# A change to a kernel

A Trainium2 kernel in raw Bass. Each change is traced through the code before it is run; then its result is given, and at the end why.

## The inputs

From the reference program:

~~~python
kernel_name = 'mk_flamingo_gated_d1_seqx_r8_3f3221'
~~~

The reference program's inputs, by name, type and shape:

~~~text
x: float32 [8, 256, 256]
ctx_2048: float32 [8, 1601, 256]
g_xattn: float32 [1]
g_ffn: float32 [1]
L0_xattn_ln_w: float32 [256]
L0_xattn_ln_b: float32 [256]
L0_xattn_wq: float32 [2048, 256]
L0_xattn_wq_scale: float32 []
L0_xattn_q_in_scale: float32 [256]
L0_xattn_wqx: float32 [2048, 256]
L0_xattn_wqx_scale: float32 []
L0_xattn_qx_in_scale: float32 [256]
L0_xattn_wk: float32 [1024, 256]
L0_xattn_wk_scale: float32 []
L0_xattn_k_in_scale: float32 [256]
L0_xattn_wv: float32 [1024, 256]
L0_xattn_wv_scale: float32 []
L0_xattn_v_in_scale: float32 [256]
L0_xattn_w_kv_x: float32 [2048, 256]
L0_xattn_qln_w: float32 [128]
L0_xattn_qln_b: float32 [128]
L0_xattn_kln_w: float32 [128]
L0_xattn_kln_b: float32 [128]
L0_xattn_qxln_w: float32 [128]
L0_xattn_qxln_b: float32 [128]
L0_xattn_kxln_w: float32 [128]
L0_xattn_kxln_b: float32 [128]
L0_xattn_wproj: float32 [256, 4096]
L0_xattn_proj_w_scale: float32 []
L0_xattn_proj_in_scale: float32 []
L0_xattn_proj_smooth: float32 [4096]
L0_ffn_router_w: float32 [8, 256]
L0_ffn_gate_up_proj: float32 [8, 256, 1024]
L0_ffn_down_proj: float32 [8, 512, 256]
L0_ffn_shared_gate_w: float32 [256, 512]
L0_ffn_shared_up_w: float32 [256, 512]
L0_ffn_shared_down_w: float32 [512, 256]
~~~

## The kernel

This version passes the check below. Parts that the changes do not touch are left out, as marked.

~~~python
from contextlib import ExitStack
import concourse.bass as bass
from concourse import mybir
ALU = mybir.AluOpType
ACT = mybir.ActivationFunctionType
AX_X = mybir.AxisListType.X
AX_XY = mybir.AxisListType.XY
F32 = mybir.dt.float32
F16 = mybir.dt.float16
BF16 = mybir.dt.bfloat16
U16 = mybir.dt.uint16
I32 = mybir.dt.int32
P = 128
B, S, H = 8, 256, 256
SC = 1601
G, HPG, D = 8, 2, 128
CK = H // P
ST = S // P
CT = (SC + P - 1) // P
LAST = SC - (CT - 1) * P
NT = ST + CT
Q = HPG * S
GW = 2 * HPG * D + 2 * D
QW = HPG * D + 2 * HPG
EW = QW + D
RW = 2 * EW
VW = D + 1
LEVER = 64.0
SLICES = (0, D, EW, EW + D, QW)
TURNED = (0, 1, 4, 2, 3)
SCALE = float(D) ** -0.5
EPS = 1e-5
FP8_MAX = 448.0
E, I = 8, 512
# ... lines 35 to 43 stand in the diff
ROW_JOBS = G * (PREP_JOBS + 1) + 4
KV_TILES = [(2 * j, 2) for j in range(CT // 2)] + [(CT - 1, 1)]
KT_TILES = [(0, 8), (8, 5)]
MX_STARTS = [0, 400, 800, SC - 401]
MX_W = 401
def rows_of(t):
    return LAST if t == CT - 1 else P
def body_jobs(attend, prep, ot, phase_a, pj):
    steps = []
    for k in range(NT):
        names = [n for n in STEP_JOBS.get(k, []) if (ot if n == "OT" else prep)]
# ... lines 55 to 60 left out
class Jobs:
    def __init__(self, half, const):
        self.half, self.const = half, const
    def slot(self):
        return self.const % 2
    def released_before(self):
        return self.half + self.const // 2
    def ready(self):
        return self.half * 2 + (self.const + 1)
    def back(self, n):
        return Jobs(self.half, self.const - n)
    def step(self):
        self.const += 1
def plan(engine, fori):
# ... lines 75 to 79 left out
    def rest(b, last):
        half = b * (ROW_JOBS // 2)
# ... lines 82 to 88 left out
    with fori(0, B - 1) as b:
        half, n = rest(b, False)
        engine.body(b + 1, 0, Jobs(half, n), pj=True)
    half, n = rest(B - 1, True)
    engine.tail(B - 1, Jobs(half, n - PREP_JOBS))
NEWTON = 3
RSQRT_STEPS = 1 + 3 * NEWTON
def rsqrt(nc, out, v, t, wait):
    yield wait(nc.vector.tensor_scalar(out.bitcast(I32), v.bitcast(I32), -0.5, float(0x5F3759DF), ALU.mult, ALU.add))
    for _ in range(NEWTON):
        yield wait(nc.vector.tensor_tensor(t, out, out, ALU.mult))
        yield wait(nc.vector.scalar_tensor_tensor(out=t, in0=t, scalar=-0.5, in1=v, op0=ALU.mult, op1=ALU.mult))
        yield wait(nc.vector.scalar_tensor_tensor(out=out, in0=t, scalar=1.5, in1=out, op0=ALU.add, op1=ALU.mult))
MOMENT_STEPS = 4 + RSQRT_STEPS
def moments(nc, stats, n, mean, rstd, tmp, eps, wait):
    me, mo, ve, vo = (stats[:, :, i] for i in (1, 4, 2, 5))
    nc.vector.tensor_tensor(tmp[0], me, mo, ALU.add)
    nc.vector.tensor_tensor(tmp[1], me, mo, ALU.subtract)
    yield wait(nc.vector.tensor_tensor(tmp[2], ve, vo, ALU.add))
    nc.vector.tensor_scalar(mean, tmp[0], 0.5, None, ALU.mult)
    yield wait(nc.vector.scalar_tensor_tensor(out=tmp[3], in0=tmp[1], scalar=0.25, in1=tmp[1], op0=ALU.mult, op1=ALU.mult))
    yield wait(nc.vector.scalar_tensor_tensor(out=tmp[3], in0=tmp[2], scalar=1.0 / n, in1=tmp[3], op0=ALU.mult, op1=ALU.add))
    yield wait(nc.vector.tensor_tensor(tmp[3], tmp[3], eps, ALU.add))
    yield from rsqrt(nc, rstd, tmp[3], tmp[2], wait)
def attention_block(nc, a, x1_dram, inv_smooth, slots):
    with ExitStack() as ctx:
        def sb(name, shape, dt):
            return ctx.enter_context(nc.sbuf_tensor(name, shape, dt))
        def sem(name):
            return ctx.enter_context(nc.semaphore(name))
# ... lines 119 to 125 left out
        cols = sb("cols", [P, 32], F32)
# ... lines 127 to 129 left out
        eps_w = sb("eps_w", [P, 10 + CT], F32)
# ... lines 131 to 151 left out
        eps_step = sem("eps_step")
# ... lines 153 to 169 left out
        with nc.sbuf_tensor("w_stage", [P, 4, WC], F32) as w_stage, \
# ... lines 171 to 181 left out
            def _(sp):
# ... lines 183 to 186 left out
                for src, dst in ((a["cols"], cols[:, 0:COL["coef"]]),
# ... lines 188 to 191 left out
                    sp.dma_start(dst, src).then_inc(small_loaded, 16)
                for n, (src, hi, lo) in enumerate(loads):
                    if n >= 4:
                        sp.wait_ge(w_part, n - 3)
                    sp.dma_start(w_stage[:, n % 4, 0:src.shape[1]], src).then_inc(w_loaded[n % 4], 16)
                sp.wait_ge(inv_stored, 16)
            @block.scalar
            def _(act):
                seen = 0
                for n, (src, hi, lo) in enumerate(loads):
# ... lines 202 to 205 left out
                    nc.scalar.activation(hi, w_stage[:, n % 4, :], ACT.Copy).then_inc(w_hi, 1)
# ... lines 207 to 209 left out
            def _(dve):
# ... lines 211 to 222 left out
                nc.vector.tensor_tensor(shift[:], shift[:], key_bias[:], ALU.subtract).then_inc(rows_made, 1)
                dve.wait_ge(rows_made, 2)
                nc.vector.tensor_reduce(key_mean[:], key_row[:, 0], AX_X, ALU.add)
                nc.vector.tensor_reduce(key_bias[:], key_row[:, 1], AX_X, ALU.add)
                seen_hi = 0
                def key_columns(i):
                    c, n = loads[pieces[i]][1]
                    dve.wait_ge(key_prod, i + 1)
                    nc.vector.tensor_reduce(key_col[:, i % 2].rearrange("p g s h -> p (g s h)"),
                                            key_part[:, i % 2].rearrange("p g s h d -> p (g s h) d"), AX_X, ALU.add).then_inc(key_sum, 1)
# ... lines 233 to 236 left out
                    nc.vector.tensor_tensor(self_cols(c, n, low), key_col[:, i % 2], self_cols(c, n, top), ALU.subtract)\
                        .then_inc(key_sum, 1)
                for n, (src, hi, lo) in enumerate(loads):
                    dve.wait_ge(w_loaded[n % 4], 16 * (n // 4 + 1))
                    if n in pieces:
                        c, k = hi
                        nc.vector.tensor_copy(self_cols(c, k, slice(0, HPG * D)), staged(n, c, slice(0, HPG * D))).then_inc(w_cast, 1)
                        nc.vector.tensor_copy(self_cols(c, k, slice(QW, EW)), staged(n, c, slice(HPG * D, GW // 2))).then_inc(w_part, 1)
                        if pieces.index(n):
                            key_columns(pieces.index(n) - 1)
                    elif lo is None:
                        nc.vector.tensor_copy(hi, w_stage[:, n % 4, :]).then_inc(w_part, 1)
                    else:
                        seen_hi += 1
                        k_cols = w_stage[:, n % 4, :].rearrange("p (g s n) -> p g s n", s=2, n=D)[:, :, 0, :]
                        nc.vector.tensor_reduce(w_mean[:, 0, :], k_cols, AX_X, ALU.add).then_inc(w_center_step, 1)
# ... lines 253 to 255 left out
                        nc.vector.tensor_tensor(k_cols, k_cols, w_mean[:, 1, :].unsqueeze(2).to_broadcast([P, G, D]), ALU.subtract)\
                            .then_inc(w_centered, 1)
                        dve.wait_ge(w_hi, seen_hi)
                        nc.vector.tensor_tensor(lo, w_stage[:, n % 4, :], hi, ALU.subtract).then_inc(w_part, 1)
                key_columns(len(pieces) - 1)
                nc.vector.reciprocal(inv_scale[:], scale_in[:])
# ... lines 262 to 272 stand in the diff
            @block.gpsimd
            def _(pool):
                nc.gpsimd.memset(ident32[:], 0.0).then_inc(zeroed, 1)
                pool.wait_ge(zeroed, 1)
                nc.gpsimd.affine_select(out=ident32[:], in_=ident32[:], compare_op=ALU.not_equal, fill=1.0, base=0,
# ... lines 278 to 282 left out
                for i, n in enumerate(pieces):
# ... lines 284 to 287 left out
                    for g in range(WG):
                        row = (k * WG + g) * 2 * EW
                        last = nc.gpsimd.tensor_tensor(
# ... lines 291 to 293 left out
                            key_row[:, 0].unsqueeze(2).to_broadcast([P, 2, HPG, D]), ALU.mult)
# ... lines 295 to 315 left out
        raw_self = sb("raw_self", [P, ST, RW], F32)
        bent = sb("bent", [P, ST, 4, D], F32)
        keyed = sb("keyed", [P, 2, ST, 4], F32)
        raw_k = sb("raw_k", [P, CT, D], F32)
        stats = sb("stats", [P, 10 + CT, 6], F32)
        st_a = sb("st_a", [P, 10 + CT], F32)
# ... lines 322 to 327 stand in the diff
        selfT_hi = sb("selfT_hi", [P, 2, 5, S], F16)
        selfT_lo = sb("selfT_lo", [P, 2, 5, S], F16)
        kxT_hi = sb("kxT_hi", [P, 2, SC], F16)
        kxT_lo = sb("kxT_lo", [P, 2, SC], F16)
# ... lines 332 to 348 left out
        x1_stored = sem("x1_stored")
        x_step = sem("x_step")
        xq_hi_done = sem("xq_hi_done")
        ctx_hi_done = sem("ctx_hi_done")
# ... lines 353 to 360 stand in the diff
        kxT_hi_done = sem("kxT_hi_done")
        keyed_step = sem("keyed_step")
        keyed_done = sem("keyed_done")
# ... lines 364 to 380 left out
        rq_done = sem("rq_done")
        init_done = sem("init_done")
        blank = v_lo[:, 1].rearrange("p t n -> p (t n)").bitcast(F32)[:, 0:H]
# ... lines 384 to 389 stand in the diff
            return slot_free[jobs.slot()], jobs.released_before() + 1
        def parity_of(g, parity):
            return g % 2 if parity is None else parity
        class Body:
            def index(self, b, g, parity, pair):
                self.b, self.g = b, g
                self.at = b * G + g if not isinstance(b, int) or b >= 0 else None
                self.pr = b * G + g + 1 if self.at is not None else 0
                self.ap = parity_of(g, parity)
                self.pp = 1 - self.ap
                self.pair = b * (G // 2) + (g // 2 if pair is None else pair)
        def order(steps, attend, phase_a):
            if attend or not phase_a:
                return steps
            return [sum(ROUND_JOBS.values(), [])] + [[n for n in names if n[:2] != "XA"] for names in steps]
        class PE(Body):
            def __init__(self, pe):
                self.pe, self.seen = pe, {}
            def start(self, jobs):
                if not (isinstance(jobs.half, int) and jobs.released_before() == 0):
                    self.pe.wait_ge(slot_free[jobs.slot()], jobs.released_before())
                return work[:, jobs.slot(), :]
            def job(self, name, jobs):
# ... lines 413 to 415 left out
                if kind == "XA":
                    pe.wait_ge(rq_done, (self.b + 1) * ST + ST)
                    wb = w[:, 0:512].bitcast(BF16).rearrange("p (n s) -> p n s", s=S)
                    for st in range(ST):
                        for n in range(4):
                            o = slice((j * 4 + n) * P, (j * 4 + n + 1) * P)
                            last = nc.tensor.transpose(wb[:, n, st * P:(st + 1) * P], rq[:, st, o], identb[:])
                elif kind == "SP":
                    if j == 0 and self.new_row:
                        pe.wait_ge(*self.seen["XA1"])
                    for to, n, t, at in ((0, QW, 0, 0), (QW, D, 1, QW), (512, QW, 3, EW), (512 + QW, D, 2, EW + QW)):
                        for i in range(2 * CK):
                            src = (xq_hi, xq_lo)[i % 2]
# ... lines 429 to 431 left out
                elif kind == "KV":
                    pe.wait_ge(ctx_split, (self.row + 1) * CK)
                    t0, n = KV_TILES[j]
# ... lines 435 to 442 left out
                elif kind == "ST":
                    pe.wait_ge(self_norm[j], self.pr + 1)
                    pe.wait_ge(keyed_done, self.pr + 1)
                    for i, s in enumerate(TURNED):
                        last = nc.tensor.transpose(w[:, i * P:(i + 1) * P], raw_self[:, j, SLICES[s]:SLICES[s] + D], ident32[:])
                elif kind == "KT":
                    t0, n = KT_TILES[j]
                    pe.wait_ge(k_norm, self.pr * 2 + (j + 1))
# ... lines 451 to 453 left out
                elif kind == "MX":
                    if j == 0:
                        pe.wait_ge(kxT_hi_done, self.pr * 2 + 2)
# ... lines 457 to 460 left out
                elif kind == "MS":
                    if j == 0:
                        pe.wait_ge(selfT_hi_done, self.pr * ST + 2)
# ... lines 464 to 466 left out
                elif kind in ("NS", "NC"):
                    context = int(kind == "NC")
                    pe.wait_ge(mx_step, self.pr * 2 + (1 + context))
# ... lines 470 to 486 left out
            def scores(self, k, ahead=0):
# ... lines 488 to 492 left out
                if k == 0:
                    pe.wait_ge(*self.seen["ST1"])
# ... lines 495 to 530 left out
            def body(self, b, g, jobs, attend=True, prep=True, ot=True, phase_a=False, new_row=False, pj=False, parity=None, pair=None):
# ... lines 532 to 538 left out
                for k, names in enumerate(steps):
                    if attend and k + LEAD < NT:
                        self.scores(k + LEAD)
                    if prep and k + LEAD >= NT and len(steps) == NT:
# ... lines 543 to 550 left out
            def tail(self, b, jobs):
                self.ot = b * G + G
                for name in ("OT", "PJ0", "PJ1"):
                    self.job(name, jobs)
        class ACTE(Body):
            def __init__(self, act):
                self.act = act
            def job(self, name, jobs):
# ... lines 559 to 564 left out
                if kind == "XA":
                    wb = w[:, 0:512].bitcast(BF16).rearrange("p (n s) -> p n s", s=S)
                    for i in range(4):
                        n = j * 4 + i
                        last = nc.scalar.activation(xq_hi[:, n // CK, n % CK, :], wb[:, i, :], ACT.Copy, scale=col("in_scale", n))
                    last.then_inc(xq_hi_done, 1)
                elif kind == "SP":
                    nc.scalar.activation(raw_self[:, j, :].rearrange("p (s n) -> p s n", n=EW),
                                         w.rearrange("p (s n) -> p s n", n=512)[:, :, 0:EW], ACT.Copy)
                    nc.scalar.activation(v_hi[:, pp, j, 0:D], w[:, 512 + QW:512 + EW], ACT.Copy, scale=col("wv_s"))\
                        .then_inc(vself_hi_done, 1)
                elif kind == "KV":
                    t0, n = KV_TILES[j]
                    r = rows_of(t0)
# ... lines 579 to 593 stand in the diff
                        nc.scalar.activation(selfT_hi[:, pp, o:o + n, tokens],
                                             w[:, o * P:(o + n) * P].rearrange("p (h s) -> p h s", s=P),
                                             ACT.Identity, bias=shift[:, by:by + 1])
                    nc.scalar.activation(selfT_hi[:, pp, 2, tokens], w[:, 2 * P:3 * P], ACT.Copy).then_inc(selfT_hi_done, 1)
                elif kind == "KT":
                    c0 = KT_TILES[j][0] * P
                    n = min(SC - c0, KT_TILES[j][1] * P)
                    nc.scalar.activation(kxT_hi[:, pp, c0:c0 + n], w[:, 0:n], ACT.Copy).then_inc(kxT_hi_done, 1)
                elif kind in ("NS", "NC"):
                    at = 3 if kind == "NC" else 0
                    nc.scalar.activation(selfT_lo[0:1, pp, at:at + HPG, :].rearrange("p h s -> p (h s)"), w[0:1, 0:Q], ACT.Copy,
                                         scale=1.0 / LEVER).then_inc(free, 1)
                elif kind == "OT":
# ... lines 607 to 615 left out
            def exp(self, k, ahead=0):
                act, a_ = self.act, (self.pr if ahead else self.at)
# ... lines 618 to 623 left out
                nc.scalar.activation(p_f[0:r, k % RING, :], s, ACT.Exp, scale=SCALE)
                nc.scalar.activation(p_hi[0:r, k % RING, :], s, ACT.Exp, scale=SCALE).then_inc(exp_done, 1)
            def body(self, b, g, jobs, attend=True, prep=True, ot=True, phase_a=False, new_row=False, pj=False, parity=None, pair=None):
                self.index(b, g, parity, pair)
                self.cat_g = G - 1 if pj else g - 1
                steps = order(body_jobs(attend, prep, ot, phase_a, pj), attend, phase_a)
# ... lines 630 to 632 left out
                for k, names in enumerate(steps):
                    if attend and k + 1 < NT:
                        self.exp(k + 1)
                    if attend and prep and k + 1 == NT:
# ... lines 637 to 639 left out
                    if attend and phase_a and k in CTX_HI_STEPS:
                        self.split_ctx(CTX_HI_STEPS.index(k))
                if not attend:
                    self.exp(0, 1)
            def tail(self, b, jobs):
                self.cat_g = G - 1
                self.job("OT", jobs)
# ... lines 647 to 656 stand in the diff
            def magnitudes(self, y, wait):
                wait(nc.vector.tensor_scalar(y, y, FP8_MAX, -FP8_MAX, ALU.min, ALU.max))
                wait(nc.vector.tensor_scalar(q_mag[:].bitcast(U16), y.bitcast(U16), 0x7F80, 0x0040,
                                             ALU.bitwise_and, ALU.bitwise_or))
                return nc.vector.tensor_scalar(q_mag[:], q_mag[:], 1.5 * 2.0 ** -6, 2.0 ** 20, ALU.max, ALU.mult)
            def norm_tokens(self):
                dve, base = self.dve, (self.b + 1) * X_STEPS
                dve.wait_ge(x_loaded, (self.b + 1) * 16 + 16)
                n = [0]
                def wait(ins):
                    n[0] += 1
                    ins.then_inc(x_step, 1)
                    dve.wait_ge(x_step, base + n[0])
                for rnd in range(2):
                    for st in range(ST):
                        last = nc.vector.bn_stats(x_stats[:, st, :], xt[:, st, :])
                    wait(last)
                    for i, _ in enumerate(moments(nc, x_stats[:], H, x_mean[:], x_rstd[:], [x_tmp[:, i] for i in range(4)],
                                                  eps_x[:], wait)):
                        if i % 5 == 4:
                            yield
                    for st in range(ST):
                        last = nc.vector.tensor_scalar(xt[:, st, :], xt[:, st, :], x_mean[:, st:st + 1], x_rstd[:, st:st + 1],
                                                       ALU.subtract, ALU.mult)
                    wait(last)
                    yield
                wait(nc.vector.tensor_tensor(xt[:], xt[:], lnw_bc[:].unsqueeze(1).to_broadcast([P, ST, H]), ALU.mult))
                yield
                wait(nc.vector.tensor_tensor(xt[:], xt[:], lnb_bc[:].unsqueeze(1).to_broadcast([P, ST, H]), ALU.add))
                for st in range(ST):
                    yield
                    wait(nc.vector.tensor_tensor(rq[:, st, :].rearrange("p (t n) -> p t n", t=4),
                                                 xt[:, st, :].unsqueeze(1).to_broadcast([P, 4, H]), inv_scale[:], ALU.mult))
                assert n[0] == X_STEPS
            def token_magnitudes(self, st):
                dve, base, n = self.dve, (self.b + 1) * (2 * ST) + 2 * st, [0]
                if not (isinstance(self.b, int) and self.b < 0 and st == 0):
                    dve.wait_ge(rq_done, (self.b + 1) * ST + st)
                if self.at is not None and st == 0:
                    dve.wait_ge(ro_done, self.at)
                def wait(ins):
                    n[0] += 1
                    ins.then_inc(rq_step, 1)
                    dve.wait_ge(rq_step, base + n[0])
                self.magnitudes(rq[:, st, :], wait).then_inc(rq_mag, 1)
            def job(self, name, jobs):
# ... lines 703 to 706 left out
                if kind == "XA":
                    wb = w[:, 0:512].bitcast(BF16).rearrange("p (n s) -> p n s", s=S)
                    dve.wait_ge(xq_hi_done, (self.b + 1) * 2 + (j + 1))
                    for i in range(4):
                        n = j * 4 + i
                        last = nc.vector.scalar_tensor_tensor(
                            out=xq_lo[:, n // CK, n % CK, :], in0=wb[:, i, :], scalar=col("in_scale", n),
                            in1=xq_hi[:, n // CK, n % CK, :], op0=ALU.mult, op1=ALU.subtract)
                    last.then_inc(free, 1)
                elif kind == "SP":
                    dve.wait_ge(vself_hi_done, self.pr * ST + j + 1)
                    nc.vector.scalar_tensor_tensor(out=v_lo[:, pp, j, :], in0=w[:, 512 + QW:512 + EW], scalar=col("wv_s"),
# ... lines 719 to 724 stand in the diff
                    dve.wait_ge(kv_evac, self.pr * len(KV_TILES) + (j + 1))
                    o = w[0:r, 0:n * 2 * D].rearrange("p (t n) -> p t n", n=2 * D)
                    nc.vector.tensor_tensor(v_lo[0:r, pp, ST + t0:ST + t0 + n, :], o[:, :, D:2 * D],
                                            v_hi[0:r, pp, ST + t0:ST + t0 + n, 0:D], ALU.subtract).then_inc(free, 1)
# ... lines 729 to 741 stand in the diff
                    nc.vector.tensor_tensor(selfT_lo[:, pp, 2, tokens], w[:, 2 * P:3 * P], selfT_hi[:, pp, 2, tokens], ALU.subtract)
                    for o, n, by in ((0, 2, 0), (3, 2, 1)):
                        last = nc.vector.scalar_tensor_tensor(
                            out=selfT_lo[:, pp, o:o + n, tokens], in0=w[:, o * P:(o + n) * P].rearrange("p (h s) -> p h s", s=P),
                            scalar=shift[:, by:by + 1], in1=selfT_hi[:, pp, o:o + n, tokens], op0=ALU.add, op1=ALU.subtract)
                    last.then_inc(free, 1)
                elif kind == "KT":
                    c0 = KT_TILES[j][0] * P
                    n = min(SC - c0, KT_TILES[j][1] * P)
                    dve.wait_ge(kxT_hi_done, self.pr * 2 + (j + 1))
                    nc.vector.tensor_tensor(kxT_lo[:, pp, c0:c0 + n], w[:, 0:n], kxT_hi[:, pp, c0:c0 + n], ALU.subtract)\
# ... lines 753 to 766 left out
                elif kind == "PJ":
                    dve.wait_ge(work_ready, jobs.ready())
                    if j == 0:
                        dve.wait_ge(xres_loaded, self.pj * 16 + 16)
# ... lines 771 to 807 stand in the diff
                nc.vector.tensor_tensor(mx[:, 0, 4:8], mx[:, 0, 4:8], mx[:, 1, 4:8], ALU.max).then_inc(mx_done, 1)
                dve.wait_ge(mx_done, self.pr + 1)
                nc.vector.tensor_scalar(mx_neg[:, 4:8], mx[:, 0, 4:8], -1.0, None, ALU.mult).then_inc(mx_step, 1)
            def low(self, k, ahead=0):
                r = P if k < ST else rows_of(k - ST)
                self.dve.wait_ge(exp_done, (self.pr if ahead else self.at) * NT + (k + 1 + EXP_CREDIT))
                nc.vector.tensor_tensor(p_lo[0:r, k % RING, :], p_f[0:r, k % RING, :], p_hi[0:r, k % RING, :], ALU.subtract)\
                    .then_inc(plo_dve, 1)
            def take_outputs(self, src, g):
                dve, a_ = self.dve, self.at
                dve.wait_ge(p_free, a_ * NT + (RING + (ST if src == 0 else NT)))
                if src == 0:
                    dve.wait_ge(smooth_loaded[self.ap], self.pair * 16 + 16)
                nc.vector.reciprocal(o_rinv[:, src, 0:3], o_ps[:, 0, D:3 * VW:VW])
                nc.vector.reciprocal(o_rinv[:, src, 3:4], o_ps[:, 1, D:D + 1]).then_inc(o_recip, 1)
                dve.wait_ge(o_recip, a_ * 2 + (src + 1))
                for j in range(4):
                    last = nc.vector.scalar_tensor_tensor(
                        out=yo[:, (src * 4 + j) * P:(src * 4 + j + 1) * P], in0=o_ps[:, j // 3, (j % 3) * VW:(j % 3) * VW + D],
                        scalar=o_rinv[:, src, j:j + 1], in1=smooth[:, self.ap, (src * 2 + j // 2) * D:(src * 2 + j // 2 + 1) * D],
                        op0=ALU.mult, op1=ALU.mult)
                last.then_inc(o_free, 1)
            def round_outputs(self, a_):
                dve, base, n = self.dve, a_ * Q_STEPS, [0]
                dve.wait_ge(o_free, a_ * 2 + 3)
                def wait(ins):
                    n[0] += 1
                    ins.then_inc(q_step, 1)
                    dve.wait_ge(q_step, base + n[0])
                self.magnitudes(yo[:], wait).then_inc(ro_mag, 1)
                assert n[0] == Q_STEPS
            def split_ctx(self, c):
                self.dve.wait_ge(ctx_hi_done, self.b * CK + (CK + c + 1))
                nc.vector.tensor_tensor(ctx_lo[:, c, :], ctx_in[:], ctx_hi[:, c, :], ALU.subtract).then_inc(ctx_split, 1)
            def body(self, b, g, jobs, attend=True, prep=True, ot=True, phase_a=False, new_row=False, pj=False, parity=None, pair=None):
                self.index(b, g, parity, pair)
# ... lines 844 to 847 left out
                if not attend:
                    for _ in tokens:
                        pass
                    for st in range(ST):
                        self.token_magnitudes(st)
                    for c in range(CK):
                        self.split_ctx(c)
                for k, names in enumerate(steps):
                    if attend:
                        if k % 2 == 1:
                            self.low(k + 1)
                        if prep and k + 1 == NT:
# ... lines 860 to 868 left out
                    if attend and k >= 5:
                        next(tokens, None)
                    if attend and phase_a and k in MAG_STEPS:
                        self.token_magnitudes(MAG_STEPS.index(k))
                    if attend and phase_a and k in CTX_LO_STEPS:
                        self.split_ctx(CTX_LO_STEPS.index(k))
                if attend:
                    assert next(tokens, None) is None
# ... lines 877 to 880 left out
            def tail(self, b, jobs):
                self.pj = b
                self.round_outputs(b * G + (G - 1))
                jobs.step()
# ... lines 885 to 891 stand in the diff
            def round_sum(self, y, n, ready, done):
                self.pool.wait_ge(ready, n + 1)
                nc.gpsimd.tensor_tensor(q_sum[:], y, q_mag[:], ALU.add).then_inc(done, 1)
# ... lines 895 to 900 stand in the diff
                    n[0] += 1
                    ins.then_inc(keyed_step, 1)
                    self.pool.wait_ge(keyed_step, base + n[0])
                parts = raw_self[:].rearrange("p t (s n) -> p t s n", n=EW)
                centre, spread = (x[:, 0:10].rearrange("p (t i) -> p t i", i=5)[:, :, 0:4] for x in (mean, rstd))
                term, part = keyed[:, 0], keyed[:, 1]
                by_src = [x.rearrange("p t (s h) -> p t s h", h=HPG) for x in (term, part)]
                over = [ST, 2, HPG]
                nc.gpsimd.tensor_tensor(by_src[0], parts[:, :, :, HPG * D:HPG * D + HPG], parts[:, :, :, HPG * D + HPG:QW], ALU.add)
                nc.gpsimd.memset(raw_self[:, :, QW:QW + 1], LEVER)
                wait(nc.gpsimd.tensor_tensor(by_src[1], centre.rearrange("p t (s h) -> p t s h", h=HPG),
                                             key_mean[:].unsqueeze(1).unsqueeze(3).to_broadcast([P] + over), ALU.mult))
                wait(nc.gpsimd.tensor_tensor(term, term, part, ALU.subtract))
                wait(nc.gpsimd.tensor_tensor(term, term, spread, ALU.mult))
                nc.gpsimd.tensor_tensor(parts[:, :, :, 0:HPG * D:D], by_src[0],
                                        key_bias[:].unsqueeze(1).unsqueeze(3).to_broadcast([P] + over), ALU.add).then_inc(keyed_done, 1)
            def round_tokens(self, st, step):
                n = (self.b + 1) * ST + st
                if step == 0:
                    self.round_sum(rq[:, st, :], n, rq_mag, rq_sum)
                else:
                    self.round_difference(rq[:, st, :], n, rq_sum, rq_done)
            def body(self, b, g, jobs, attend=True, prep=True, ot=True, phase_a=False, new_row=False, pj=False, parity=None, pair=None):
                pool = self.pool
                self.index(b, g, parity, pair)
                steps = order(body_jobs(attend, prep, ot, phase_a, pj), attend, phase_a)
# ... lines 927 to 929 left out
                for k, names in enumerate(steps):
                    if attend and k % 2 == 0 and k + 1 < NT:
                        m = k + 1
                        r = P if m < ST else rows_of(m - ST)
# ... lines 934 to 950 stand in the diff
                        self.round_difference(ro[:], self.at - 1, ro_sum, ro_done)
                    if attend and phase_a and k in ROUND_STEPS:
                        for n in ROUND_STEPS[k]:
# ... lines 954 to 960 left out
        class SP(Body):
# ... lines 962 to 966 left out
            def load_tokens(self, row, to, done):
                self.sp.dma_start(to[:], a["x"][bass.ds(row, 1)].rearrange("a (t p) n -> p (a t) n", p=P)).then_inc(done, 16)
            def body(self, b, g, jobs, attend=True, prep=True, ot=True, phase_a=False, new_row=False, pj=False, parity=None, pair=None):
                sp = self.sp
                self.index(b, g, parity, pair)
# ... lines 972 to 985 left out
                if prep:
# ... lines 987 to 991 left out
                if pj:
                    names = sum(body_jobs(attend, prep, ot, phase_a, pj), [])
                    self.residual(b - 1, Jobs(jobs.half, jobs.const + names.index("PJ1")))
# ... lines 995 to 1000 left out
            def tail(self, b, jobs):
                self.residual(b, Jobs(jobs.half, jobs.const + 2))
        with nc.Block() as block:
            @block.sync
            def _(sp):
                sp.wait_ge(p_free, RING)
                sp.dma_start(slots.rearrange("(j p) n -> p j n", p=P), blank.unsqueeze(1).to_broadcast([P, NB, H]))\
# ... lines 1008 to 1012 left out
            def _(pe):
# ... lines 1014 to 1016 left out
            def _(act):
# ... lines 1018 to 1020 left out
            def _(dve):
                nc.vector.memset(v_hi[:], 1.0).then_inc(exp_done, EXP_CREDIT)
                nc.vector.memset(v_lo[:], 0.0).then_inc(p_free, RING)
                nc.vector.memset(stats[:], 0.0).then_inc(init_done, 1)
                nc.vector.memset(eps_x[:], EPS).then_inc(o_free, 1)
                nc.vector.memset(x_mean[:], 0.0).then_inc(x1_stored, 16)
                nc.vector.memset(raw_k[:], 0.0).then_inc(init_done, 1)
                dve.wait_ge(init_done, 2)
# ... lines 1029 to 1034 stand in the diff
TOK = TG * P
TT = B * ST
U = E + 1
NB = TT + E - 1
# ... lines 1039 to 1042 left out
STEPS = [("shared", r, c) for r in range(SHARED_FIRST) for c in range(FC)] + [("block", j, 0) for j in range(NB)]\
    + [("shared", r, c) for r in range(SHARED_FIRST, NG) for c in range(FC)]
NS = len(STEPS)
def experts_block(nc, a, x1, x_slots, y_slots, out):
    with ExitStack() as ctx:
        def sb(name, shape, dt):
            return ctx.enter_context(nc.sbuf_tensor(name, shape, dt))
        def sem(name):
            return ctx.enter_context(nc.semaphore(name))
        ident = sb("e_ident", [P, P], F32)
        before = sb("e_before", [P, P], BF16)
# ... lines 1054 to 1079 left out
        stats = sb("e_stats", [P, TT, 6], F32)
        mean = sb("e_mean", [P, TT], F32)
        rstd = sb("e_rstd", [P, TT], F32)
# ... lines 1083 to 1104 left out
        acc = ctx.enter_context(nc.psum_tensor("acc", [P, TG, H], F32))
# ... lines 1106 to 1173 left out
        with nc.Block() as block:
            @block.sync
            def _(sp):
                def load_part(n):
# ... lines 1178 to 1180 left out
                    if i < CK:
                        src = a["w_gu"][u, i * P:(i + 1) * P, :]
                    else:
                        src = a["w_dn"][u].rearrange("(c p) n -> p c n", p=P)
                    sp.dma_start(staged(n), src).then_inc(w_loaded[n % STAGE], 16)
# ... lines 1186 to 1217 left out
            def _(pe):
# ... lines 1219 to 1352 left out
            def _(act):
# ... lines 1354 to 1377 left out
                def take_block(s):
# ... lines 1379 to 1382 left out
                    nc.scalar.activation(yb[:, j % 2, :], acc[:, (j % 2) * 2, :], ACT.Copy, scale=gate[:, 1:2]).then_inc(y_taken, 1)
# ... lines 1384 to 1390 left out
                for s in range(NS):
# ... lines 1392 to 1394 left out
                    if s == 3:
                        act.wait_ge(logits_done, 1)
                        act.wait_ge(route_step, 1)
                        nc.scalar.activation(sig[:], top[:], ACT.Tanh, scale=0.5).then_inc(sig_done, 1)
# ... lines 1399 to 1414 left out
            def _(dve):
                def split_lo(n):
                    dve.wait_ge(w_hi, n + 1)
                    hi, lo = part(n)
                    nc.vector.tensor_tensor(lo, staged(n), hi, ALU.subtract).then_inc(w_lo_dve, 1)
                n_norm = [0]
                def norm_wait(ins):
                    n_norm[0] += 1
                    ins.then_inc(norm_step, 1)
                    dve.wait_ge(norm_step, n_norm[0])
                def norm(r):
                    t0, t1 = r * TG, (r + 1) * TG
# ... lines 1427 to 1430 left out
                    for _ in moments(nc, stats[:, t0:t1], H, mean[:, t0:t1], rstd[:, t0:t1], [tmp[:, i, t0:t1] for i in range(4)],
                                     eps[:, t0:t1], norm_wait):
# ... lines 1433 to 1437 left out
                def turned_lo(r):
                    dve.wait_ge(xT_hi_done, r + 1)
                    nc.vector.tensor_tensor(xT_lo[:, :, r * TOK:(r + 1) * TOK], turn[:], xT_hi[:, :, r * TOK:(r + 1) * TOK],
                                            ALU.subtract).then_inc(xT_done, 1)
                def block_lo(j):
                    dve.wait_ge(bT_hi_done, j + 1)
                    nc.vector.tensor_tensor(bT_lo[:, j % 2], turn[:, j % 2, 0:CK * P].rearrange("p (k n) -> p k n", k=CK),
                                            bT_hi[:, j % 2], ALU.subtract).then_inc(bT_done, 1)
# ... lines 1446 to 1450 left out
                def hidden_lo(s):
                    dve.wait_ge(h_hi_done, s + 1)
                    nc.vector.tensor_tensor(h_lo[:, s % 2, :], gu[:, s % 2, 0, :], h_hi[:, s % 2, :], ALU.subtract).then_inc(b_split, 1)
                def take_group(r, s):
# ... lines 1455 to 1460 left out
                    ins = nc.vector.scalar_tensor_tensor(out=x, in0=acc[:], scalar=gate[:, 1:2], in1=x, op0=ALU.mult, op1=ALU.add)
                    ins.then_inc(group_taken, 1)
                def add_routed(r):
# ... lines 1464 to 1467 left out
                    nc.vector.tensor_tensor(x, x, xn[:, r * TG:(r + 1) * TG], ALU.add).then_inc(y_added, 1)
                m = [0]
                def route(ins):
                    m[0] += 1
                    ins.then_inc(route_step, 1)
# ... lines 1473 to 1489 left out
                def assign():
# ... lines 1491 to 1507 left out
                    nc.vector.tensor_scalar(expert[:], expert_f[:], float(E - 1), 1.0, ALU.min, ALU.add).then_inc(expert_done, 1)
                norm_wait(nc.vector.memset(eps[:], EPS))
# ... lines 1510 to 1514 left out
                nc.vector.tensor_tensor(router_lo[:], router[:], router_hi[:], ALU.subtract).then_inc(router_done, 1)
# ... lines 1516 to 1546 left out
            def _(pool):
                def split_lo(n):
                    pool.wait_ge(w_hi, n + 1)
                    hi, lo = part(n)
                    nc.gpsimd.tensor_tensor(lo, staged(n), hi, ALU.subtract).then_inc(w_lo_pool, 1)
                def hidden_lo(s):
                    pool.wait_ge(h_hi_done, s + 1)
                    nc.gpsimd.tensor_tensor(h_lo[:, s % 2, :], h_f[:, s % 2, :], h_hi[:, s % 2, :], ALU.subtract).then_inc(h_split, 1)
# ... lines 1555 to 1600 left out
_IN_SCALES = ["L0_xattn_q_in_scale", "L0_xattn_k_in_scale", "L0_xattn_v_in_scale", "L0_xattn_qx_in_scale"]
def kernel(**inputs):
# ... lines 1603 to 1624 left out
    cols = [get(n).reshape(CK, P)[c] for n in _IN_SCALES for c in range(CK)]
# ... lines 1626 to 1643 left out
~~~

## The check

Each version is built for the chip and then run in the instruction-level simulator with its race detector on. The run must end, and the outputs must be finite and agree with the reference within bounds. A version can fail by a data race, a semaphore race, a deadlock, NaN or inf, wrong values, a read of memory that it has not written, or a refusal by the build. The simulator fills memory that was never written with NaN and refuses most reads of bytes that still belong to an earlier tile. The race detector takes semaphore waits and drains, with what follows from them, as order. Queue order serves between TensorE's matmuls and transposes, except in the row-tile case below; on another engine it does not order a compute instruction's write after an earlier compute instruction's read, whatever the distance. It also counts as data races, when nothing orders them, two engines on one PSUM bank and 32-partition quadrant, reads included; two matmuls from different row tiles of one tiling mode into one bank and quadrant; and two Pool instructions in which different Q7 cores both read or both write the same 16 partitions, the cores being counted from each operand's start partition. A wait on an engine's compute instruction covers its earlier compute instructions. Most reads of SBUF or PSUM bytes last written under another tensor's name are refused, padding included.

## Change 1, to the kernel above

~~~diff
--- before.py
+++ after.py
@@ -35,9 +35,9 @@
 FC = I // P
 LEAD = 2
 RING = 3
-STEP_JOBS = {0: ["SP0", "KV0"], 1: ["SP1", "KV1"], 2: ["KV2", "KV3"], 3: ["KV4", "KV5"], 4: ["KV6", "OT"], 5: ["ST0"],
-             6: ["ST1", "KT0"], 7: ["MS0"], 8: ["MS1", "KT1"], 9: ["MX0", "MX1"], 10: ["NS", "MX2", "MX3"],
-             11: ["MX4"], 12: ["MX5", "MX6"], 13: ["MX7"], 14: ["NC"]}
+STEP_JOBS = {0: ["SP0", "SP1"], 1: ["KV0", "KV1"], 2: ["KV2", "KV3"], 3: ["KV4", "KV5"], 4: ["KV6", "OT"], 5: ["ST0"],
+             6: ["ST1"], 7: ["MS0", "KT0"], 8: ["MS1", "KT1"], 9: ["NS", "MX0", "MX1"], 10: ["MX2", "MX3"],
+             11: ["MX4", "MX5"], 12: ["MX6", "MX7"], 14: ["NC"]}
 ROUND_JOBS = {12: ["XA0"], 13: ["XA1"]}
 OUTPUT_JOBS = {5: ["PJ0"], 6: ["PJ1"]}
 PREP_JOBS = 25
@@ -262,11 +262,11 @@
                 nc.vector.tensor_tensor(cols[:, 24:27], cols[:, 16:19], cols[:, 16:19], ALU.mult).then_inc(eps_step, 1)
                 dve.wait_ge(eps_step, 1)
                 nc.vector.reciprocal(cols[:, 27:30], cols[:, 24:27]).then_inc(eps_step, 1)
-                nc.vector.memset(eps_w[:], EPS).then_inc(eps_step, 1)
+                nc.vector.memset(eps_w[:], EPS / 2).then_inc(eps_step, 1)
                 dve.wait_ge(eps_step, 3)
                 for i in range(10):
                     w = [0, 0, 2, 2, 1][i % 5]
-                    last = nc.vector.tensor_scalar(eps_w[:, i:i + 1], cols[:, 27 + w:28 + w], EPS, None, ALU.mult)
+                    last = nc.vector.tensor_scalar(eps_w[:, i:i + 1], cols[:, 27 + w:28 + w], EPS / 2, None, ALU.mult)
                 dve.wait_ge(coef_step, 1)
                 nc.vector.scalar_tensor_tensor(out=cols[:, 30:31], in0=col("pw_s"), scalar=col("pin_s"), in1=col("coef"),
                                                op0=ALU.mult, op1=ALU.mult).then_inc(coef_step, 1)
@@ -322,6 +322,7 @@
         st_b = sb("st_b", [P, 10 + CT], F32)
         st_c = sb("st_c", [P, 10 + CT], F32)
         st_d = sb("st_d", [P, 10 + CT], F32)
+        consts = sb("consts", [P, 6], F32)
         mean = sb("mean", [P, 10 + CT], F32)
         rstd = sb("rstd", [P, 10 + CT], F32)
         norm_bias = sb("norm_bias", [P, ST, 5], F32)
@@ -353,8 +354,13 @@
         ctx_split = sem("ctx_split")
         vself_hi_done = sem("vself_hi_done")
         kv_evac = sem("kv_evac")
-        stat_step = sem("stat_step")
+        self_stats = sem("self_stats")
+        k_stats = sem("k_stats")
+        consts_made = sem("consts_made")
+        moment_step = sem("moment_step")
+        self_moments = sem("self_moments")
         self_norm = [sem("self_norm0"), sem("self_norm1")]
+        bent_done = sem("bent_done")
         norm_bias_done = sem("norm_bias_done")
         k_norm = sem("k_norm")
         selfT_hi_done = sem("selfT_hi_done")
@@ -384,6 +390,7 @@
         slots_cleared = sem("slots_cleared")
         EXP_CREDIT = 2
         CTX_HI_STEPS, CTX_LO_STEPS = (6, 10), (7, 11)
+        SCALE_JOBS = (5, 6)
         DVE_LO = 8
         POOL_LO = NT - DVE_LO
         def released(jobs):
@@ -579,15 +586,16 @@
                     o = w[0:r, 0:n * 2 * D].rearrange("p (t n) -> p t n", n=2 * D)
                     nc.scalar.activation(raw_k[0:r, t0:t0 + n, :], o[:, :, 0:D], ACT.Copy)
                     nc.scalar.activation(v_hi[0:r, pp, ST + t0:ST + t0 + n, 0:D], o[:, :, D:2 * D], ACT.Copy).then_inc(kv_evac, 1)
-                    if j == len(KV_TILES) - 1:
-                        act.wait_ge(norm_bias_done, self.pr + 1)
-                        for st in range(ST):
-                            for i, s in enumerate(SLICES):
-                                o = raw_self[:, st, s + 1:s + D]
-                                src = bent[:, st, i, 1:D] if i < 4 else o
-                                last = nc.scalar.activation(o, src, ACT.Identity, bias=norm_bias[:, st, i:i + 1],
-                                                            scale=rstd[:, st * 5 + i:st * 5 + i + 1])
-                            last.then_inc(self_norm[st], 1)
+                    if j in SCALE_JOBS:
+                        st = SCALE_JOBS.index(j)
+                        if st == 0:
+                            act.wait_ge(norm_bias_done, self.pr + 1)
+                        for i, s in enumerate(SLICES):
+                            o = raw_self[:, st, s + 1:s + D]
+                            src = bent[:, st, i, 1:D] if i < 4 else o
+                            last = nc.scalar.activation(o, src, ACT.Identity, bias=norm_bias[:, st, i:i + 1],
+                                                        scale=rstd[:, st * 5 + i:st * 5 + i + 1])
+                        last.then_inc(self_norm[st], 1)
                 elif kind == "ST":
                     tokens = slice(j * P, (j + 1) * P)
                     for o, n, by in ((0, 2, 0), (3, 2, 1)):
@@ -647,10 +655,9 @@
                 jobs.step()
                 jobs.step()
         X_STEPS = 2 * (2 + MOMENT_STEPS) + 2 + ST
-        NORM_JOBS = (3, 4)
+        BEND_JOB = 4
         Q_STEPS = 2
         MAG_STEPS = (3, 9)
-        STAT_STEPS = 2 * (1 + MOMENT_STEPS)
         class DVE(Body):
             def __init__(self, dve):
                 self.dve = dve
@@ -719,6 +726,8 @@
                                                    in1=v_hi[:, pp, j, 0:D], op0=ALU.mult, op1=ALU.subtract).then_inc(free, 1)
                     for i, c in enumerate(SLICES):
                         last = nc.vector.bn_stats(stats[:, j * 5 + i, :], raw_self[:, j, c:c + D])
+                    if j == 1:
+                        last.then_inc(self_stats, 1)
                 elif kind == "KV":
                     t0, n = KV_TILES[j]
                     r = rows_of(t0)
@@ -729,13 +738,9 @@
                     for t in range(t0, t0 + n):
                         last = nc.vector.bn_stats(stats[0:r, 10 + t, :], raw_k[0:r, t, :])
                     if j == len(KV_TILES) - 1:
-                        for _ in self.norms(last, 1):
-                            pass
-                    if t0 + n == KT_TILES[0][1]:
-                        self.chain = self.norm_self(last)
-                    if j in NORM_JOBS:
-                        for _ in range(8):
-                            next(self.chain, None)
+                        last.then_inc(k_stats, 1)
+                    if j == BEND_JOB:
+                        self.bend()
                 elif kind == "ST":
                     dve.wait_ge(selfT_hi_done, self.pr * ST + j + 1)
                     tokens = slice(j * P, (j + 1) * P)
@@ -771,37 +776,19 @@
                     nc.vector.scalar_tensor_tensor(out=x_res[:, j, :], in0=w[:, 0:H], scalar=col("coef"), in1=x_res[:, j, :],
                                                    op0=ALU.mult, op1=ALU.add).then_inc(free, 1)
                 jobs.step()
-            def norms(self, last, half, after_mean=None):
-                lo, hi = ((0, 10 + KT_TILES[0][1]), (10 + KT_TILES[0][1], 10 + CT))[half]
-                dve, base = self.dve, self.pr * STAT_STEPS + half * (STAT_STEPS // 2)
-                n = [0]
-                def wait(ins):
-                    n[0] += 1
-                    ins.then_inc(stat_step, 1)
-                    dve.wait_ge(stat_step, base + n[0])
-                wait(last)
-                yield
-                for _ in moments(nc, stats[:, lo:hi], D, mean[:, lo:hi], rstd[:, lo:hi],
-                                 [x[:, lo:hi] for x in (st_a, st_b, st_c, st_d)], eps_w[:, lo:hi], wait):
-                    if after_mean and n[0] >= 4:
-                        next(after_mean, None)
-                    yield
-                assert n[0] * 2 == STAT_STEPS
             def bend(self):
+                self.dve.wait_ge(self_moments, self.pr + 1)
                 for st in range(ST):
                     for i in range(4):
                         nc.vector.scalar_tensor_tensor(out=bent[:, st, i, :], in0=raw_self[:, st, SLICES[i]:SLICES[i] + D],
                                                        scalar=mean[:, st * 5 + i:st * 5 + i + 1], in1=gain[:, i // 2, :],
                                                        op0=ALU.subtract, op1=ALU.mult)
-                        yield
-            def norm_self(self, last):
-                yield from self.norms(last, 0, self.bend())
                 by_token = [x[:, 0:10].rearrange("p (t i) -> p t i", i=5) for x in (mean, rstd)]
+                nc.vector.scalar_tensor_tensor(out=norm_bias[:, :, 4], in0=by_token[0][:, :, 4], scalar=-1.0, in1=by_token[1][:, :, 4],
+                                               op0=ALU.mult, op1=ALU.mult).then_inc(bent_done, 1)
+                self.dve.wait_ge(bent_done, self.pr + 1)
                 nc.vector.scalar_tensor_tensor(out=norm_bias[:, :, 0:4], in0=bent[:, :, :, 0], scalar=-1.0, in1=by_token[1][:, :, 0:4],
-                                               op0=ALU.mult, op1=ALU.mult)
-                nc.vector.scalar_tensor_tensor(out=norm_bias[:, :, 4], in0=by_token[0][:, :, 4], scalar=-1.0, in1=by_token[1][:, :, 4],
                                                op0=ALU.mult, op1=ALU.mult).then_inc(norm_bias_done, 1)
-                yield
             def maxima(self, jobs):
                 dve = self.dve
                 dve.wait_ge(*released(jobs))
@@ -885,7 +872,9 @@
                 self.job("PJ0", jobs)
                 self.job("PJ1", jobs)
         ROUND_STEPS = {4: (0,), 8: (1,), 10: (2,), 11: (3,)}
-        NORM_TILES = {4: KT_TILES[0], 6: KT_TILES[1]}
+        POLISH = 2
+        MOMENT_WAITS = 7 + 4 * POLISH
+        K_NORM_STEP = 5
         class Pool(Body):
             def __init__(self, pool):
                 self.pool = pool
@@ -895,6 +884,40 @@
             def round_difference(self, dst, n, summed, done):
                 self.pool.wait_ge(summed, n + 1)
                 nc.gpsimd.tensor_tensor(dst, q_sum[:], q_mag[:], ALU.subtract).then_inc(done, 1)
+            def moments(self, which, done):
+                lo, hi = ((0, 10), (10, 10 + CT))[which]
+                base, n = self.pr * (2 * MOMENT_WAITS) + which * MOMENT_WAITS, [0]
+                tt = nc.gpsimd.tensor_tensor
+                def wait(ins):
+                    n[0] += 1
+                    ins.then_inc(moment_step, 1)
+                    self.pool.wait_ge(moment_step, base + n[0])
+                me, mo, ve, vo = (stats[:, lo:hi, i] for i in (1, 4, 2, 5))
+                m, y, s, t, u, v = (x[:, lo:hi] for x in (mean, rstd, st_a, st_b, st_c, st_d))
+                half, eighth, per_n, minus_half, three_halves = (consts[:, i:i + 1].to_broadcast([P, hi - lo]) for i in range(5))
+                tt(s, me, mo, ALU.add)
+                tt(t, me, mo, ALU.subtract)
+                wait(tt(u, ve, vo, ALU.add))
+                tt(m, s, half, ALU.mult)
+                tt(v, t, eighth, ALU.mult)
+                wait(tt(u, u, per_n, ALU.mult))
+                wait(tt(v, v, t, ALU.mult))
+                wait(tt(v, v, u, ALU.add))
+                wait(tt(v, v, eps_w[:, lo:hi], ALU.add))
+                wait(tt(u, v, v, ALU.add))
+                wait(tt(y, u, minus_half, ALU.pow))
+                for i in range(POLISH):
+                    wait(tt(t, y, y, ALU.mult))
+                    wait(tt(t, t, v, ALU.mult))
+                    wait(tt(t, three_halves, t, ALU.subtract))
+                    last = tt(y, y, t, ALU.mult)
+                    if i < POLISH - 1:
+                        wait(last)
+                if done:
+                    last.then_inc(done, 1)
+                    self.pool.wait_ge(done, self.pr + 1)
+                else:
+                    wait(last)
             def key_terms(self):
                 base, n = self.pr * 3, [0]
                 def wait(ins):
@@ -934,17 +957,19 @@
                         pool.wait_ge(exp_done, self.at * NT + (m + 1 + EXP_CREDIT))
                         nc.gpsimd.tensor_tensor(p_lo[0:r, m % RING, :], p_f[0:r, m % RING, :], p_hi[0:r, m % RING, :],
                                                 ALU.subtract).then_inc(plo_pool, 1)
-                    if prep and k in NORM_TILES:
-                        t0, t1 = NORM_TILES[k][0], sum(NORM_TILES[k])
-                        half = int(t0 > 0)
-                        pool.wait_ge(stat_step, self.pr * STAT_STEPS + (half + 1) * (STAT_STEPS // 2))
-                        if half == 0:
-                            self.key_terms()
-                        r = P
-                        o = raw_k[0:r, t0:t1, 1:D]
-                        nc.gpsimd.tensor_tensor(o, o, rstd[0:r, 10 + t0:10 + t1].unsqueeze(2).to_broadcast([r, t1 - t0, D - 1]),
-                                                ALU.mult)
-                        nc.gpsimd.memset(raw_k[0:r, t0:t1, 0:1], LEVER).then_inc(k_norm, 1)
+                    if prep and k == 1:
+                        pool.wait_ge(self_stats, self.pr + 1)
+                        self.moments(0, self_moments)
+                    if prep and k == 2:
+                        self.key_terms()
+                    if prep and k == K_NORM_STEP:
+                        pool.wait_ge(k_stats, self.pr + 1)
+                        self.moments(1, None)
+                        for t0, n in KT_TILES:
+                            o = raw_k[:, t0:t0 + n, 1:D]
+                            nc.gpsimd.tensor_tensor(o, o, rstd[:, 10 + t0:10 + t0 + n].unsqueeze(2).to_broadcast([P, n, D - 1]),
+                                                    ALU.mult)
+                            nc.gpsimd.memset(raw_k[:, t0:t0 + n, 0:1], LEVER).then_inc(k_norm, 1)
                     if attend and ot and k == 1:
                         self.round_sum(yo[:], self.at - 1, ro_mag, ro_sum)
                     if attend and ot and k == 2:
@@ -1029,6 +1054,10 @@
                 plan(DVE(dve), dve.Fori)
             @block.gpsimd
             def _(pool):
+                for i, c in enumerate((0.5, 0.125, 0.5 / D, -0.5, 1.5)):
+                    last = nc.gpsimd.memset(consts[:, i:i + 1], c)
+                last.then_inc(consts_made, 1)
+                pool.wait_ge(consts_made, 1)
                 plan(Pool(pool), pool.Fori)
 TG = 4
 NG = B * ST // TG
~~~

### Trace

1. Hunks in order.
 - `STEP_JOBS`: reorders prep jobs (SP1 to step 0, KV0 to step 1, KT0 to step 7, NS and MX regrouped).
 - Setup: `eps_w` now holds `EPS / 2` and scaled `EPS / 2`.
 - New SBUF tensor `consts` [P, 6] F32.
 - Semaphores: `stat_step` goes; `self_stats`, `k_stats`, `consts_made`, `moment_step`, `self_moments`, `bent_done` come. `SCALE_JOBS = (5, 6)`.
 - ACT KV: scaling of `raw_self` token tile 0 in KV5, tile 1 in KV6.
 - DVE: `BEND_JOB = 4`; `self_stats` after SP1; `k_stats` after the last KV; `norms` and `norm_self` removed; `bend` is now a straight sequence.
 - Pool: `moments`, `POLISH`, `MOMENT_WAITS`, `K_NORM_STEP`; steps 1, 2 and 5 of prep; `consts` memsets before `plan`.

2. Job count. Prep jobs in the new table, OT aside: 2 SP, 7 KV, 2 ST, 2 KT, 2 MS, 8 MX, NS and NC give 25. `PREP_JOBS = 25` agrees. All engines take the order from `body_jobs`, so slots keep in step. MX0 stands after KT1 and MS0 after ST1, as their waits `kxT_hi_done` 2 and `selfT_hi_done` 2 need.

3. `consts`: columns 0 to 4 are written by five memsets, the last increments `consts_made`, and `pool.wait_ge(consts_made, 1)` covers the earlier four. `moments` reads only `range(5)`, so column 5 is never read.

4. Arithmetic in `Pool.moments`. The value v becomes 0.125 t² + 0.5 u/D + EPS/2 (scaled), half of variance plus eps. Then u = 2v, y = u to the power -0.5, and each polish computes y(1.5 - v y²). That is a correct Newton step. The formula is sound, and padding rows have zero stats from the initial memset, so v stays positive. For pow on Pool the Trainium skill does not say whether it is legal.

5. Hazards inside `moments`. `tt(s, ...)` and `tt(t, ...)` carry no wait, but `wait(tt(u, ve, vo, ALU.add))` follows and covers them. `tt(m, s, half)` and `tt(v, t, eighth)` are covered by the wait on `u * per_n`. Each later write has a wait after the previous read. The two calls use columns 0:10 and 10:23, disjoint. All operands start at partition 0, so each core serves its own partitions. The next body's write to `mean` and `rstd` follows `self_stats`, which DVE increments after waiting `vself_hi_done`; that ACT increment comes after the earlier scaling. These are ordered.

6. Step counts of `moment_step`, first body, `self.pr = 0`. In call 0 the waits are u, u·per_n, v·t, v+u, v+eps, u=v+v, y: 7. Polish i=0: three plus `wait(last)`, total 11. Polish i=1: three, total 14; `last` is not waited since `i < POLISH - 1` is false. Then `if done:` sends the last increment to `self_moments`, not to `moment_step`. So `moment_step` stands at 14.

7. Call 1: `base` = 0·30 + 1·15 = 15, as `MOMENT_WAITS = 7 + 4 * POLISH` = 15. Its first wait increments the counter to 15 and then executes `wait_ge(moment_step, 16)`. Does anything else increment `moment_step`? Only this `wait` helper, and Pool is now stopped at it. The value 16 never comes. This is a certain hang at Pool's prep step 5 of the first body: `k_norm` is never raised and PE's KT0 waits for ever.

8. Anything met before that point? Removed waits: the old Pool code ran `key_terms` after `pool.wait_ge(stat_step, ...)` for the whole first half. In the old chain `after_mean` issued the eight bend instructions from n = 4 on, ahead of the last counted DVE step, so that wait covered the bends' reads. The new call is

 `if prep and k == 2: self.key_terms()`

 with no wait on DVE.

9. What does `key_terms` write? `parts[:, :, :, 0:HPG * D:D]` with n = EW = 388: columns 0 and 128 of each half, that is 0, 128, 388, 516 of `raw_self`. These are the first four of `SLICES` = (0, 128, 388, 516, 260). `bend` reads `raw_self[:, st, SLICES[i]:SLICES[i] + D]` for i = 0 to 3, column 0 of each slice included, and then uses `bent[:, :, :, 0]` to form `norm_bias`. So Pool overwrites bytes that DVE's bend must read first.

10. Is there an order between them? `bend` begins with `wait_ge(self_moments, self.pr + 1)`, which orders Pool's moments before the bend. Pool's `key_terms` comes after those moments and waits only on `keyed_step`, its own counter. `bent_done` is incremented by DVE and waited only by DVE. `keyed_done` is waited by PE, not DVE. Attending Pool steps up to step 2 also wait `exp_done`, for increments that ACT makes with no dependence on KV4's bend in that body; the first body does not attend at all. Lines 927 to 929 stand before the step loop, hence before `self_moments` of this body, and cannot wait for its bend. No edge closes the pair: a DVE read and a Pool write of the same bytes are unordered.

11. Other columns. The memset at `QW` touches slice 4's first element, which only `bn_stats` read, covered by `self_stats`. The key-sum columns 256 to 259 are not read by the bend. ACT's scaling writes s+1 onward after `norm_bias_done`, hence after all bends. `bent` to `norm_bias` is covered by the `bent_done` wait, and ACT's next reuse follows `vself_hi_done`.

12. Which comes first in the run? In the first body Pool does moments 0, then `key_terms` at step 2, and stalls only at step 5 after `k_stats`. `k_stats` comes from DVE's KV6, which follows KV4's bend in DVE's queue. So both sides of the race of step 10 have been executed before Pool can reach the unsatisfiable wait.

13. Weighing. Two faults are certain: the unordered overwrite of `raw_self` columns 0, 128, 388, 516 against the bend, and the `moment_step` count of 14 against a base of 15. The race is met earlier on every schedule, because the hang's own precondition lies after the bend. The overwritten values would also spoil `norm_bias`. The forecast is a data race, with a hang as the alternative should races be reported only after the run ends.

Verdict before the run: it fails with a data race (chance of passing: 2 in 100).

### Result

The version failed with a data race.

~~~text
RaceCondition: Single-core race (core 0)
WRITE(raw_self) without proper synchronization with prior op READ(raw_self) which is DVE instruction #173, but this WRITE is only synchronized with DVE instructions through #157.
Prior Instruction I-9745 : DVE TensorScalarPtr wait:S[self_moments]>=1 out=[dt.float32@bent_set:[[1024, 128], [1, 128]]] in=[dt.float32@raw_self_set:[[1552, 128], [1, 128]], dt.float32@mean_set:[[23, 128], [1, 1]], dt.float32@gain_set:[[256, 128], [1, 128]]] op0=AluOpType.subtract reverse0=False op1=AluOpType.mult reverse1=False apply_transpose=False is_tensor_scalar_addr=False is_scalar_tensor_tensor=True is_tensor_tensor_scan=False negate_second_output=False 
Current Instruction I-12312 :  PL TensorTensor wait:S[keyed_step]>=3 out=[dt.float32@raw_self_set:[[1552, 128], [388, 4], [128, 2]]] in=[dt.float32@keyed_set:[[16, 128], [1, 8]], dt.float32@key_bias_set:[[2, 128], [0, 2], [1, 2], [0, 2]]] op=AluOpType.add  update:S[keyed_done]++1
Prior Instruction Traceback:
  File 
~~~

## Trying a fix

Steps 9 and 10 found it. DVE read #173, I-9745, belongs to `bend`; the Pool write I-12312 is the last `key_terms` add, synchronized only through DVE #157. Pool needs `bent_done` first, at step 4 as before. Steps 6 and 7 also stand: 14 increments against base 15.

~~~diff
--- before.py
+++ after.py
@@ -887,5 +887,5 @@
             def moments(self, which, done):
                 lo, hi = ((0, 10), (10, 10 + CT))[which]
-                base, n = self.pr * (2 * MOMENT_WAITS) + which * MOMENT_WAITS, [0]
+                base, n = self.pr * (2 * MOMENT_WAITS - 1) + which * (MOMENT_WAITS - 1), [0]
                 tt = nc.gpsimd.tensor_tensor
                 def wait(ins):
@@ -961,5 +961,6 @@
                         pool.wait_ge(self_stats, self.pr + 1)
                         self.moments(0, self_moments)
-                    if prep and k == 2:
+                    if prep and k == 4:
+                        pool.wait_ge(bent_done, self.pr + 1)
                         self.key_terms()
                     if prep and k == K_NORM_STEP:
~~~

`bent_done` follows all eight bend reads in DVE's queue, so the overwrite is ordered. DVE reaches it in KV4, step 3, and Pool waits at step 4 after issuing its low part for 5, before PE's ST0 at step 5; no cycle is seen. The counts become 14 and 15, 29 per body, matching the bases. The remaining risk lies in left-out lines, such as where the maxima stand against NS, and in hazards the first fault hid. Chance of passing: 77 in 100.

The patched version passed the check.

The run confirms that both faults are gone together; neither hunk was tested alone, and the patched version was not run on a chip. The wait cures the race. Given up is `key_terms` at step 2, ahead of the bend; `k == 3` is another place, untried. The forecast's steps and "low part for 5" fit attending bodies: otherwise, with `phase_a`, `order` puts a list in front, and KV4 and ST0 stand at 4 and 6.

## Why change 1 failed

The rule is the check's: a write must be ordered after another engine's earlier read of the same bytes. The Trainium skill's architecture overview agrees: engines run in parallel, and unsynced access to the same memory is a real hazard.

In the older passing kernel the `stat_step` wait before `key_terms` protected these lines. The eight bends were issued from n = 4 to 11, before the last counted DVE step, 15. In the first body, which does not attend, the move back to `k == 4` alone would order nothing.

The second fault has its own rule: a wait for at least a count can pass only if that many increments can come without what stands behind the wait. A base above what the earlier calls add hangs here, and one below it can let a wait pass early.

A chip could be harmed (not run): an early Pool write puts changed values into `bent[:, :, :, 0]` and so into `norm_bias`.

The trace in hindsight. Steps 9 and 10 decided it, naming the columns and the missing edge.

One false sentence, which did not affect the forecast, is in step 11. "ACT's next reuse follows `vself_hi_done`": ACT only reads `bent`, after `norm_bias_done`; DVE rewrites it, after its own wait on `vself_hi_done`.

Step 10's "the first body does not attend at all" rests on left-out lines of `plan`.

The hang of steps 6 and 7 recounts, but the failing run stopped before it. In the patched version the second call starts from the 14 increments of the first, 15 - 1, and adds 15, which makes 29 per body. That pass also settles step 4's doubt about pow for the check only.

To carry over. When a chain of steps moves from one engine to another, list for each dropped wait the reads it also covered, and check that each overwrite on the new engine is still ordered after the other engine's last read of those bytes, by that engine's semaphore or through a chain of others.
